# A change to a kernel

A Trainium2 kernel in raw Bass. Each change is traced through the code before it is run; then its result is given, and at the end why.

## The inputs

From the reference program:

~~~python
kernel_name = 'mk_hybrid_d2_jaxref_r8_b82ba6'
~~~

The reference program's inputs, by name, type and shape:

~~~text
L0_attn_a_x: float32 [4, 512, 256]
L0_attn_a_wq: float32 [256, 3072]
L0_attn_a_wkv_a: float32 [256, 128]
L0_attn_a_kv_norm_w: float32 [64]
L0_attn_a_wkv_b: float32 [64, 4096]
L0_attn_a_wo: float32 [2048, 256]
L0_attn_b_g_norm: float32 [256]
L0_attn_b_Wq: float32 [256, 2048]
L0_attn_b_Wkv: float32 [256, 256]
L0_attn_b_Wout: float32 [2048, 256]
L0_attn_b_g_out: float32 [256]
L0_ffn_weight: float32 [256, 256]
L0_ffn_scale: float32 [256]
L1_attn_a_Wq: float32 [256, 128]
L1_attn_a_Wk: float32 [256, 128]
L1_attn_a_Wv: float32 [256, 256]
L1_attn_a_Wg: float32 [256, 256]
L1_attn_a_Wgk1: float32 [256, 16]
L1_attn_a_Wgk2: float32 [16, 128]
L1_attn_a_bgk2: float32 [128]
L1_attn_a_norm_w: float32 [16]
L1_attn_a_Wo: float32 [256, 256]
L1_attn_b_lora_start_indices: int32 [4]
L1_attn_b_Wq: float32 [256, 256]
L1_attn_b_Aq: float32 [4, 16, 256]
L1_attn_b_Bq: float32 [4, 256, 16]
L1_attn_b_Wk: float32 [256, 256]
L1_attn_b_Ak: float32 [4, 16, 256]
L1_attn_b_Bk: float32 [4, 256, 16]
L1_attn_b_Wv: float32 [256, 256]
L1_attn_b_Av: float32 [4, 16, 256]
L1_attn_b_Bv: float32 [4, 256, 16]
L1_attn_b_Wo: float32 [256, 256]
L1_attn_b_Ao: float32 [4, 16, 256]
L1_attn_b_Bo: float32 [4, 256, 16]
L1_ffn_workspace: float32 [16, 256]
L1_ffn_compete_w: float32 [16, 256]
L1_ffn_compete_b: float32 [16]
L1_ffn_write_w: float32 [256, 256]
L1_ffn_write_b: float32 [256]
L1_ffn_in_proj_w: float32 [768, 256]
L1_ffn_in_proj_b: float32 [768]
L1_ffn_out_proj_w: float32 [256, 256]
L1_ffn_out_proj_b: float32 [256]
L1_ffn_ig_w: float32 [1, 256]
L1_ffn_ig_b: float32 [1]
L1_ffn_norm_pre_w: float32 [256]
L1_ffn_norm_post_w: float32 [256]
~~~

## The kernel

This version passes the check below. Parts that the changes do not touch are left out, as marked.

~~~python
from contextlib import ExitStack
import numpy as np
import concourse.bass as bass
from concourse import mybir
F32 = mybir.dt.float32
BF16 = mybir.dt.bfloat16
ALU = mybir.AluOpType
ACT = mybir.ActivationFunctionType
AX = mybir.AxisListType
P = 128
B, S, D = 4, 512, 256
TI = S // P
# ... lines 13 to 18 left out
CAUSAL_COLS = 2 * S + 2 * P
# ... lines 20 to 24 left out
    def sb(self, name, shape, dtype=F32):
        return self.ctx.enter_context(self.nc.sbuf_tensor(name, shape, dtype))
    def ps(self, name, shape, dtype=F32):
# ... lines 28 to 46 left out
MLA_H, MLA_DN, MLA_DR, MLA_R = 16, 128, 64, 64
MLA_SCALE = float((MLA_DN + MLA_DR) ** -0.5)
MLA_PAIRS = MLA_H // 2
# ... lines 50 to 66 left out
def lead_counts():
    filled, emptied, last = {}, {}, {}
    count = {"lead_by_v": 0, "lead_by_a": 0}
    for slot in sorted(LEAD_AT):
        for key, at in LEAD_AT[slot]:
# ... lines 72 to 74 left out
            emptied[key] = (who, count[who])
            last[(at,) + slot] = emptied[key]
    return filled, emptied, last
def first_rows(g, s, a, banks):
    x, ident, nh = g["x"], g["ident"], g["neg_half"]
    wq, wkv, kT, vx, qT, xnT = (g[n] for n in ("cos_wq", "cos_wkv", "cos_kT", "cos_vx", "cos_qT", "cos_xnT"))
# ... lines 81 to 90 left out
        last.then_inc(s["lead_xn"], 1)
    def scale_weights(dve, c):
        if c == 0:
# ... lines 94 to 100 stand in the diff
        src = banks[slot_of(key)]
        dve.wait_ge(s["lead_filled"], filled[key])
        if kind == "prod":
            dve.wait_ge(g["weights_loaded"], 16 * len(g["early_loads"]))
            dve.tensor_tensor(fy[:, 2 * part:2 * part + 2, :], src.rearrange("p (i d) -> p i d", i=2),
                              g["ffn_scale"][:, :].unsqueeze(1).to_broadcast([P, 2, D]),
                              ALU.mult).then_inc(s["lead_by_v"], 1)
# ... lines 108 to 114 stand in the diff
        dve.wait_ge(s["lead_norm"], 1)
        dve.tensor_scalar(t[:, 0, :], norm[:, :], FFN_EPS, FFN_EPS, ALU.max, ALU.add)
        dve.drain()
        dve.reciprocal(t[:, 2, :], t[:, 0, :])
# ... lines 119 to 126 left out
        dve.reciprocal(t[:, 6, :], t[:, 5, :])
# ... lines 128 to 152 left out
    def sum_queries(dve, u):
        dve.wait_ge(s["lead_q_sq"], u + 1)
        dve.tensor_reduce(qss[:, :], sq[:, :, :], AX.X, ALU.add)
        dve.drain()
        dve.tensor_scalar(qse[:, :], qss[:, :], 1e-12 / 256, None, ALU.add).then_inc(s["lead_q_var"], 1)
    def scale_queries(dve, u):
        dve.wait_ge(s["lead_q_rstd"], u + 1)
        if u >= 2:
            dve.wait_ge(s["lead_filled"], filled["turn", "q", u - 2])
        dve.tensor_tensor(qn[:, u % 2, :, :], raw[:, u % 2, :].rearrange("p (h c) -> p h c", h=4),
                          qrs[:, :].unsqueeze(2).to_broadcast([P, 4, P]), ALU.mult).then_inc(s["lead_qn"], 1)
# ... lines 164 to 167 left out
        at = (b, p)
# ... lines 169 to 211 left out
        at = (b, p)
# ... lines 213 to 225 left out
    def scalar(act, b, p):
        for key, at in LEAD_AT.get((b, p), ()):
# ... lines 228 to 232 left out
            if kind == "rows":
                dst = xnT[:, 0, part, :] if what == "l" else fT[:, part, :]
                act.activation(dst, src, ACT.Copy).then_inc(s["lead_by_a"], 1)
            elif kind == "keys":
                act.activation(kT[:, 0, :], src, ACT.Copy).then_inc(s["lead_by_a"], 1)
            elif kind == "turn":
                hq, i = divmod(part, TI)
                act.activation(qT[:, hq % 2, :, i * P:(i + 1) * P], src.rearrange("p (h t) -> p h t", h=4),
                               ACT.Copy).then_inc(s["lead_by_a"], 1)
# ... lines 242 to 250 left out
        if (b, p) == (1, 5):
            act.wait_ge(s["lead_by_v"], emptied["prod", "f", 1][1])
# ... lines 253 to 261 left out
    def free(pe, at, b, p):
        if (at, b, p) in last_in:
            name, n = last_in[at, b, p]
            pe.wait_ge(s[name], n)
    def tensor(pe, key, at):
        kind, what, part = key
# ... lines 268 to 272 left out
        elif kind == "prod":
            pe.wait_ge(g["weights_loaded"], 16 * len(g["early_loads"]))
            pe.wait_ge(s["lead_by_a"], emptied["rows", "f", 1][1])
            for i in range(2):
                for c in range(DC):
                    row = (2 * part + i) * P
                    last = pe.matmul(dst[:, i * D:(i + 1) * D], fT[:, c, row:row + P], g["ffn_w"][:, c, :],
                                     start=(c == 0), stop=(c == DC - 1))
        elif kind == "kv":
            pe.wait_ge(s["lead_scaled"], 1)
            pe.wait_ge(s["lead_by_a"], emptied["rows", "l", 1][1])
            for i in range(2):
                for c in range(DC):
                    row = (2 * part + i) * P
# ... lines 287 to 304 left out
def mla_attention(nc, g, w):
    with ExitStack() as ctx:
        k = Kit(nc, ctx)
        x, wap, wvo, ident, ident_b, mask_b = (g[n] for n in ("x", "wap", "wvo", "ident", "ident_b", "mask_b"))
# ... lines 309 to 328 left out
        rl = k.sb("rl", [P, 2, TI])
        rlw = k.sb("rlw", [P, TI, 2, MLA_R])
        rb = k.sb("rb", [P, S])
        probs = k.sb("probs", [P, 2, CAUSAL_COLS])
        probsT = k.sb("probsT", [P, 2, CAUSAL_COLS])
        onT = k.sb("onT", [P, MLA_PAIRS, S])
# ... lines 335 to 354 left out
        po = k.ps("po", [P, 512])
# ... lines 356 to 367 left out
        with nc.Block() as block:
            @block.sync
            def _(sp):
                sp.dma_start(x[:, 0:TI, :], w["x"][:, 0:TI, :]).then_inc(s["x0_loaded"], 16)
                sp.wait_ge(s["x0_loaded"], 16)
                sp.wait_ge(s["rows_loaded"], 64)
                sp.dma_start(wqT, w["mla_wqT"]).then_inc(s["fold_loaded"], 16)
                sp.dma_start(x[:, TI:, :], w["x"][:, TI:, :]).then_inc(s["xs_loaded"], 16)
                sp.dma_start(wo[:, :, :], w["mla_wo"]).then_inc(s["wo_loaded"], 16)
                for dst, src, done in g["early_loads"]:
                    sp.dma_start(dst, src).then_inc(done, 16)
            @block.vector
            def _(dve):
# ... lines 381 to 410 left out
                def keys_values(b, latent):
# ... lines 412 to 414 left out
                    kv, pe4 = kva[:, :, 0:MLA_R], kva[:, :, MLA_R:].rearrange("p i (q e r) -> p i q e r", q=2, e=2)
# ... lines 416 to 429 left out
                def scale_keys(b):
                    kv = kva[:, :, 0:MLA_R]
# ... lines 432 to 457 left out
                    dve.tensor_tensor(onT[:, m % MLA_PAIRS, :], po[:, :], rb[:, :], ALU.mult).then_inc(s["o_done"], 1)
# ... lines 459 to 483 left out
                for n in range(PAIRS):
# ... lines 485 to 495 left out
                    dve.reciprocal(rl[:, :, :], lsum[:, :, :]).then_inc(s["rl_ready"], 1)
# ... lines 497 to 510 left out
            def _(pool):
# ... lines 512 to 515 left out
                def widen_sums(m):
# ... lines 517 to 519 left out
                    pool.tensor_copy(rlw[:, :, :, :].rearrange("p q j r -> p j q r"),
                                     rl[:, :, :].unsqueeze(3).to_broadcast([P, 2, TI, MLA_R])).then_inc(s["rl_wide"], 1)
# ... lines 522 to 553 left out
            def _(act):
# ... lines 555 to 563 left out
                def copy_latent_queries(m):
                    act.wait_ge(s["qa_ready"], m + 1)
                    act.activation(qT[0:64, m % 2, 0, :], pq[0:64, :], ACT.Copy)
                    act.activation(qT[64:P, m % 2, 1, :], pq[64:P, :], ACT.Copy).then_inc(s["qa_copied"], 1)
                def copy_rows(b, c, src):
                    act.wait_ge(s["xt_ready"], 2 * b + c + 1)
                    act.activation(xnT[:, b % 2, c, :], src, ACT.Copy).then_inc(s["xnT_ready"], 1)
                def copy_keys(b, v, src):
                    act.wait_ge(s["kt_ready"], 2 * b + v + 1)
                    act.activation(kT[:, b % 2, v, :], src, ACT.Copy).then_inc(s["kT_ready"], 1)
                def copy_sums(m):
                    act.wait_ge(s["r_ready"], m + 1)
                    act.activation(rb[:, :], po[:, :], ACT.Copy).then_inc(s["r_copied"], 1)
                def exponents(n, j):
                    for qi in CAUSAL_ORDER:
                        if qi != 0:
                            act.wait_ge(s["max_ready"], 6 * n + 3 * j + CAUSAL_BANK[qi] + 1)
# ... lines 581 to 585 left out
                def copy_turned(n, j):
                    act.wait_ge(s["t_ready"], 6 * n + 3 * j + 1)
                    act.activation(probsT[:, j, 0:S], sc[:, j, 0:S], ACT.Copy).then_inc(s["pt_a"], 1)
                def copy_folded(part):
                    act.wait_ge(s["v_folded"], part + 1)
                    act.activation(wvo[:, 2 * part:2 * part + 2, :].rearrange("p a b -> p (a b)"), po[:, :],
                                   ACT.Copy).then_inc(s["wvo_ready"], 1)
# ... lines 593 to 617 left out
            def _(pe):
# ... lines 619 to 631 left out
                def fold_values(part):
                    pe.wait_ge(s["wo_loaded"], 32)
                    pe.wait_ge(s["o_done"], part + 1)
# ... lines 635 to 684 left out
                def turn_probs(n, j):
                    pe.wait_ge(s["e_ready"], 6 * n + 3 * j + 3)
                    for kjs in MLA_TURN_BANKS:
# ... lines 688 to 692 left out
                        last.then_inc(s["t_ready"], 1)
                def spread_sums(m):
# ... lines 695 to 698 left out
                    if m > 0:
                        pe.wait_ge(s["o_done"], m)
# ... lines 701 to 706 left out
                def attend(m):
# ... lines 708 to 716 left out
                    last.then_inc(s["o_ready"], 1)
                def project_outputs(b):
                    pe.wait_ge(s["o_done"], MLA_PAIRS * (b + 1))
                    if b + 1 < B:
                        pe.wait_ge(s["qa_copied"], MLA_PAIRS * (b + 1) + 2)
                    for half, y in enumerate((po, pq)):
                        for i in range(2):
                            for hp in range(MLA_PAIRS):
                                at = (2 * half + i) * P
                                last = pe.matmul(y[:, i * D:(i + 1) * D], onT[:, hp, at:at + P], wvo[:, hp, :],
                                                 start=(hp == 0), stop=(hp == MLA_PAIRS - 1))
                        last.then_inc(s["y_ready"], 1)
# ... lines 729 to 741 left out
                for n in range(PAIRS):
# ... lines 743 to 746 left out
                    if n + 1 < PAIRS:
                        pe.wait_ge(s["qa_copied"], n + 1)
                        if n > 0:
                            wait_for_piece(*divmod(n - 1, MLA_PAIRS))
# ... lines 751 to 771 left out
                    for key, at in LEAD_AT.get((b, p), ()):
                        if at == "pq":
                            pe.wait_ge(s["qa_copied"], n + 2)
                        else:
                            pe.wait_ge(s["o_done"], n)
                        lead["tensor"](pe, key, at)
                spread_sums(PAIRS - 1)
                attend(PAIRS - 1)
                project_outputs(B - 1)
        k.clear_sems()
# ... lines 782 to 787 stand in the diff
    if b == 0 and h < 3:
        return COS_OPENING + h
    return h + 5 if 3 <= h <= 10 else None
def cos_misc(b, h):
    pieces = []
    if b + 1 < B:
        pieces += {2: [("rows", "f", b + 1, 0)], 3: [("rows", "f", b + 1, 1)], 4: [("prod", "f", b + 1, 0)],
                   5: [("prod", "f", b + 1, 1)], 10: [("rows", "l", b + 1, 0)], 11: [("rows", "l", b + 1, 1)],
                   12: [("kv", "l", b + 1, 0)], 13: [("kv", "l", b + 1, 1)], 15: [("keys", "l", b + 1, 0)]}.get(h, [])
# ... lines 797 to 803 left out
    return pieces
def cos_ffn(kind, t):
# ... lines 806 to 812 stand in the diff
        for n in used:
            if holder[n] is not None:
                need[holder[n][0]] = max(holder[n][1], need.get(holder[n][0], 0))
        waits[key] = sorted(need.items())
        for who in set(by):
            count[who] += 1
        for n, who in zip(used, by):
            holder[n] = (who, count[who])
    def piece(key, at=7):
        who = "by_v" if key[0] in ("prod", "kv", "gla_z") else "by_a"
        banks[key] = at
        take(key, (at,), (who,))
        filled[key] = len(filled) + 1
        emptied[key] = count[who]
    def scores(b, h):
        for kj in range(TI):
            take(("scores", b, h, kj), (kj,), ("e_done",))
    def project(b, u, at=6):
        banks["project", b, u] = at
        take(("project", b, u), (at,), ("qn_ready",))
# ... lines 833 to 854 stand in the diff
        k = Kit(nc, ctx)
        x, ident, wq, wkv, wout, gout = (g[n] for n in ("x", "ident", "cos_wq", "cos_wkv", "cos_wout", "cos_gout"))
# ... lines 857 to 864 left out
        xnT, kT, vx, qT = (g["cos_" + n] for n in ("xnT", "kT", "vx", "qT"))
# ... lines 866 to 875 left out
        qss = k.sb("cos_qss", [P, 2, 4])
        qse = k.sb("cos_qse", [P, 2, 4])
# ... lines 878 to 886 stand in the diff
        rve, rrstd = k.sb("cos_rve", [P, TI]), k.sb("cos_rrstd", [P, TI])
        z1 = kk[0:GLA_LR, :, :].rearrange("p i c -> p (i c)")
# ... lines 889 to 900 stand in the diff
        order = []
        for b in range(B):
# ... lines 903 to 908 left out
        def unit(b, u):
            return b * COS_H + u - COS_OPENING
        def head(b, h):
            return b * COS_H + h
        with nc.Block() as block:
            @block.sync
# ... lines 915 to 920 stand in the diff
                    layer_norm_stats(dve, stats, mv, ve[:, :], [x[:, b * TI + i, :] for i in range(TI)], LN_EPS,
                                     s["var_ready"])
# ... lines 923 to 942 left out
                def empty(key):
                    kind, what, b, part = key
                    if kind not in ("prod", "kv", "gla_z"):
                        return
                    src = ps[:, banks[key], :]
                    dve.wait_ge(s["p_ready"], filled[key])
                    if kind == "gla_z":
                        dve.tensor_scalar(z, src, g["gla_bgk2"][:, 0:1], None, ALU.add).then_inc(s["by_v"], 1)
                        dve.drain()
                        dve.scalar_tensor_tensor(za[:, :], z, -1.0, z, ALU.mult, ALU.min).then_inc(s["za_ready"], 1)
                    elif kind == "prod":
                        if part == 0 and nth_ffn[what, b] > 0:
                            dve.wait_ge(s["n2_ready"], nth_ffn[what, b])
                        dve.tensor_tensor(fy[:, 2 * part:2 * part + 2, :], src.rearrange("p (i d) -> p i d", i=2),
                                          g["ffn_scale"][:, :].unsqueeze(1).to_broadcast([P, 2, D]),
                                          ALU.mult).then_inc(s["by_v"], 1)
# ... lines 959 to 965 stand in the diff
                    dve.tensor_scalar(t[:, 0, :], norm[:, :], FFN_EPS, FFN_EPS, ALU.max, ALU.add)
                    dve.drain()
                    dve.reciprocal(t[:, 2, :], t[:, 0, :])
# ... lines 969 to 976 left out
                    dve.reciprocal(t[:, 6, :], t[:, 5, :])
# ... lines 978 to 998 left out
                def sum_queries(b, u):
                    n = unit(b, u)
                    dve.wait_ge(s["q_sq"], n + 1)
                    dve.tensor_reduce(qss[:, n % 2, :], qsq[:, n % 2, :, :], AX.X, ALU.add)
                    dve.drain()
                    dve.tensor_scalar(qse[:, n % 2, :], qss[:, n % 2, :], 1e-12 / 256, None,
                                      ALU.add).then_inc(s["q_var"], 1)
                def scale_queries(b, u):
                    n = unit(b, u)
                    dve.wait_ge(s["q_rstd"], n + 1)
                    if n >= 2:
# ... lines 1010 to 1029 stand in the diff
                    dve.wait_ge(s["y_rstd"], b + 1)
                    for i in range(TI):
                        last = dve.tensor_scalar(yn[:, i, :], y[i], mv[:, i, 0:1], rstd[:, i:i + 1],
                                                 ALU.subtract, ALU.mult)
                    last.then_inc(s["y_done"], 1)
# ... lines 1035 to 1037 left out
                    dve.tensor_tensor(yn[:, :, :], yn[:, :, :], gout[:, :].unsqueeze(1).to_broadcast([P, TI, D]),
# ... lines 1039 to 1042 left out
                def recurrent_rows():
                    dve.wait_ge(s["rec_rstd"], 1)
                    dve.wait_ge(s["p_ready"], filled["rows", "l", B - 1, 1])
                    for i in range(TI):
# ... lines 1047 to 1054 stand in the diff
                        normalise(b, h)
                        if h == 8 and b + 1 < B:
                            finish_ffn("f", b + 1)
                        for key in cos_misc(b, h):
                            empty(key)
# ... lines 1060 to 1080 left out
                        if b >= 1:
                            if h == 3:
                                row_stats(b - 1)
                            elif h == 4:
# ... lines 1085 to 1098 stand in the diff
                def invert(kind, b):
                    pool.wait_ge(s["var_ready"], nth[kind, b] + 1)
                    pool.tensor_tensor(rstd[:, :], ve[:, :], nh[:, 0:TI], ALU.pow).then_inc(s["rstd_ready"], 1)
# ... lines 1102 to 1114 left out
                for b in range(B):
                    for h in range(COS_H):
# ... lines 1117 to 1140 left out
                    pool.wait_ge(s["y_var"], b + 1)
                    pool.tensor_tensor(rstd[:, :], ve[:, :], nh[:, 0:TI], ALU.pow).then_inc(s["y_rstd"], 1)
            @block.scalar
            def _(act):
                def empty(key):
                    kind, what, b, part = key
                    if kind in ("prod", "kv", "gla_z"):
                        return
                    src = ps[:, banks[key], :]
                    act.wait_ge(s["p_ready"], filled[key])
                    if kind == "gla_rows":
                        act.activation(xnT[:, 0, part, :], src, ACT.Copy).then_inc(s["by_a"], 1)
                    elif kind == "gla_z1":
                        act.activation(z1, src[0:GLA_LR, :], ACT.Copy).then_inc(s["by_a"], 1)
                    elif kind == "gla_q":
                        act.activation(rec["qT"][:, 0, :], src, ACT.Copy, scale=GLA_SCALE).then_inc(s["by_a"], 1)
                    elif kind == "gla_k":
                        act.activation(rec["kT"][:, 0, :], src, ACT.Copy).then_inc(s["by_a"], 1)
                    elif kind == "gla_v":
                        act.activation(rec["vT"][:, 0, part, :], src, ACT.Copy).then_inc(s["by_a"], 1)
                    elif kind == "rows":
                        dst = xnT[:, b % 2, part, :] if what == "l" else fT[:, part, :]
                        act.activation(dst, src, ACT.Copy).then_inc(s["by_a"], 1)
                    elif kind == "keys":
                        act.activation(kT[:, b % 2, :], src, ACT.Copy).then_inc(s["by_a"], 1)
                    elif kind == "turn":
                        hq, i = divmod(part, TI)
                        act.activation(qT[:, hq % 2, :, i * P:(i + 1) * P], src.rearrange("p (h t) -> p h t", h=4),
                                       ACT.Copy).then_inc(s["by_a"], 1)
                def square(b, u):
                    n = unit(b, u)
                    act.wait_ge(s["q_ready"], n + 1)
                    if n >= 2:
                        act.wait_ge(s["q_var"], n - 1)
                    act.activation(qsq[:, n % 2, :, :].rearrange("p h c -> p (h c)"),
                                   ps[:, banks["project", b, u], :], ACT.Square).then_inc(s["q_sq"], 1)
                def squares(what, b):
                    act.wait_ge(s["by_v"], emptied["prod", what, b, 1])
# ... lines 1179 to 1186 left out
                def exponents(b, h):
                    n = head(b, h)
                    for kj in range(TI):
                        act.wait_ge(s["s_ready"], TI * n + kj + 1)
# ... lines 1191 to 1200 stand in the diff
                        if h + 1 < COS_H:
                            exponents(b, h + 1)
                        u = cos_unit(b, h)
                        if u is not None:
                            square(b, u)
                            empty(("turn", "q", b, u))
                        for key in cos_misc(b, h):
                            empty(key)
# ... lines 1209 to 1222 left out
                        if b >= 1:
                            if h == 10:
# ... lines 1225 to 1237 stand in the diff
                def free(key):
                    for name, n in waits[key]:
                        pe.wait_ge(s[name], n)
                def fill(key):
                    kind, what, b, part = key
                    dst = ps[:, banks[key], :]
                    free(key)
                    if kind == "gla_rows":
                        pe.wait_ge(s["rec_xn"], 1)
                        for i in range(TI):
                            last = pe.transpose(dst[:, i * P:(i + 1) * P], xn[:, i, part * P:(part + 1) * P], ident[:, :])
                    elif kind == "gla_z":
                        pe.wait_ge(s["by_a"], emptied["gla_z1", "r", 0, 0])
                        last = pe.matmul(dst, g["gla_wgk2"][:, :], z1, start=True, stop=True)
                    elif kind in ("gla_z1", "gla_q", "gla_k", "gla_v"):
                        pe.wait_ge(g["late_loaded"], LOADED)
                        pe.wait_ge(s["by_a"], emptied["gla_rows", "r", 0, 1])
# ... lines 1255 to 1263 left out
                    elif kind == "prod":
                        pe.wait_ge(s["by_a"], emptied["rows", what, b, 1])
# ... lines 1266 to 1270 left out
                    elif kind == "kv":
                        pe.wait_ge(s["by_a"], emptied["rows", "l", b, 1])
# ... lines 1273 to 1277 left out
                    elif kind == "keys":
                        pe.wait_ge(s["kn_ready"], b)
                        for i in range(TI):
                            last = pe.transpose(dst[:, i * P:(i + 1) * P], kn[:, i, :], ident[:, :])
                    elif kind == "turn":
                        n = unit(b, part)
                        pe.wait_ge(s["qn_ready"], n + 1)
                        for h in range(4):
                            last = pe.transpose(dst[:, h * P:(h + 1) * P], qn[:, n % 2, h, :], ident[:, :])
                    last.then_inc(s["p_ready"], 1)
                def project(b, u):
                    hq, i = divmod(u, TI)
                    free(("project", b, u))
                    if u == 0:
                        pe.wait_ge(s["by_a"], emptied["rows", "l", b, 1])
# ... lines 1293 to 1296 left out
                def scores(b, h):
                    hq = h // 4
                    if h == 0 and b > 0:
                        pe.wait_ge(s["by_a"], emptied["keys", "l", b, 0])
                    if h % 4 == 0 and (b > 0 or h > 0):
                        pe.wait_ge(s["by_a"], emptied["turn", "q", b, TI * hq + TI - 1])
                    for kj in range(TI):
# ... lines 1304 to 1342 stand in the diff
                        if u is not None:
                            project(b, u)
                        attend(b, h)
                        if u is not None:
                            fill(("turn", "q", b, u))
                        for key in cos_misc(b, h):
# ... lines 1349 to 1362 stand in the diff
GLA_H, GLA_DK, GLA_DV, GLA_LR = 16, 8, 16, 16
GLA_SCALE = float(GLA_DK ** -0.5)
# ... lines 1365 to 1374 left out
def gla_pieces(t):
    b, p = divmod(t, GLA_PAIRS)
    before = {1: (("ms", b - 1, 0),), 5: (("y", b - 1, 0),), 6: (("y", b - 1, 1),)}
    ahead = {2: (("turn", b + 1, 0), ("turn", b + 1, 1)), 3: (("z1", b + 1, 0), ("q", b + 1, 0)),
# ... lines 1379 to 1384 left out
def gla_plan():
    holder = [None] * 8
    banks, waits, filled, emptied = {}, {}, {}, {}
    count = {"emptied_v": 0, "emptied_a": 0}
    def take(key, used, freed):
        need = {}
        for n in used:
            if holder[n] is not None:
                need[holder[n][0]] = max(holder[n][1], need.get(holder[n][0], 0))
            holder[n] = freed
        waits[key] = sorted(need.items())
    def piece(key, at):
        who = "emptied_v" if key[0] in GLA_BY_VECTOR else "emptied_a"
        count[who] += 1
        banks[key], filled[key], emptied[key] = at, len(filled) + 1, count[who]
        take(key, (at,), (who, count[who]))
    for n, key in enumerate(GLA_OPENING):
        piece(key, GLA_OPENING_BANKS[n % len(GLA_OPENING_BANKS)])
    turn = 0
# ... lines 1404 to 1415 left out
def gated_linear_attention(nc, g, count, loads, loaded):
    with ExitStack() as ctx:
        k = Kit(nc, ctx)
        x, ident = g["x"], g["ident"]
# ... lines 1420 to 1444 left out
        ps = k.ps("gla_ps", [P, 8, 512])
# ... lines 1446 to 1453 left out
        with nc.Block() as block:
            @block.sync
            def _(sp):
                for dst, src, done in loads:
                    sp.dma_start(dst, src).then_inc(done, 16)
                sp.wait_ge(loaded, 16 * len(loads))
# ... lines 1460 to 1609 left out
            def _(act):
                def copy(key, dst, scale=1.0):
                    act.wait_ge(s["filled"], filled[key])
                    act.activation(dst, bank(key), ACT.Copy, scale=scale).then_inc(s["emptied_a"], 1)
                def normalise_rows(b):
                    act.wait_ge(s["shift_ready"], b)
                    if b > 1:
                        act.wait_ge(s["filled"], filled["turn", b - 1, 1])
# ... lines 1618 to 1654 left out
                def project(b, p):
# ... lines 1656 to 1659 left out
                    elif p == 3:
                        act.wait_ge(s["filled"], filled["z1", b, 0])
                        act.activation(z1[:, :], bank(("z1", b, 0))[0:GLA_LR, :], ACT.Copy).then_inc(s["emptied_a"], 1)
# ... lines 1663 to 1699 left out
            def _(pe):
                def free(key):
                    for name, n in waits[key]:
                        pe.wait_ge(s[name], n)
# ... lines 1704 to 1709 left out
                def fill(key):
# ... lines 1711 to 1720 left out
                    elif kind == "ffn_prod":
                        pe.wait_ge(s["emptied_a"], emptied["ffn_rows", B - 1, 1])
                        for i in range(2):
                            row = (2 * part + i) * P
# ... lines 1725 to 1735 left out
                    elif kind == "y":
                        pe.wait_ge(s["ogT_ready"], 2 * b + 2)
                        for i in range(2):
                            row = (2 * part + i) * P
# ... lines 1740 to 1763 left out
                def sums(t):
# ... lines 1765 to 1814 left out
def workspace_programs(k, g, slots, ps, tag, early, out=None, free=None, hooks={}):
    x, ident = g["x"], g["ident"]
# ... lines 1817 to 1827 left out
    rows = shared("rows", [P, S])
# ... lines 1829 to 2127 left out
    def by_tensor(pe):
# ... lines 2129 to 2131 left out
        def turn(r, b):
# ... lines 2133 to 2281 left out
LORA_H = 16
# ... lines 2283 to 2297 left out
    last = B * LORA_GROUPS - 1
# ... lines 2299 to 2318 left out
        at = it // LORA_GROUPS + 2
# ... lines 2320 to 2338 left out
def lora_plan():
# ... lines 2340 to 2344 left out
    count = {"emptied_v": 0, "emptied_a": 0, "max_done": 0, "exp_done": 0}
    def take(key, used, by):
        need = {}
        for n in used:
            if holder[n] is not None:
                need[holder[n][0]] = max(holder[n][1], need.get(holder[n][0], 0))
        waits[key] = sorted(need.items())
        for n, who in zip(used, by):
            holder[n] = (who, count[who] + 1)
        for who in set(by):
            count[who] += 1
    def pieces(listed, given=None):
        at = 0
        for position, piece in enumerate(listed):
# ... lines 2359 to 2392 left out
def lora_programs(k, g, room, ps, x_before, hooks):
    x, ident, ident_b, mask_b, rope = (g[n] for n in ("x", "ident", "ident_b", "mask_b", "lora_rope"))
# ... lines 2395 to 2403 left out
    at = 0
# ... lines 2405 to 2417 left out
    at = 0
# ... lines 2419 to 2427 left out
    rl = k.sb("lora_rl", [P, 2, TI, 4])
    on = held["on"].rearrange("p (b i h c) -> p b i h c", b=2, i=TI, h=LORA_H)
    onT = held["onT"].rearrange("p (c s) -> p c s", c=DC)
# ... lines 2431 to 2438 left out
        half = LORA_HD // 2
# ... lines 2440 to 2447 left out
        for kind in range(2):
# ... lines 2449 to 2495 left out
    def by_vector(dve):
        def empty(piece):
            if piece[0] not in LORA_BY_VECTOR:
                return
            kind, b, part = piece
            at = banks[piece]
            src = ps[:, at, :]
            dve.wait_ge(s["filled"], filled[piece])
            if kind == "fold":
                dst = wqk[:, :, :, :] if part == "qk" else wvo[:, b % 2, :, :, :]
                dve.tensor_tensor(dst, ps[:, at:at + 2, :].rearrange("p c (n d) -> p c n d", n=2),
                                  g["lora_w" + part][:, :, :, :], ALU.add).then_inc(s["emptied_v"], 1)
            elif kind == "shift":
                dve.tensor_copy(qT2[:, :], src).then_inc(s["emptied_v"], 1)
            elif kind == "out":
                rows = src.rearrange("p (i h s) -> p i h s", i=TI, h=4)
                h = 4 * (b % LORA_GROUPS)
                dve.reciprocal(rl[:, b % 2, :, :], rows[:, :, :, LORA_HD])
                dve.drain()
                dve.tensor_tensor(on[:, b // LORA_GROUPS % 2, :, h:h + 4, :], rows[:, :, :, 0:LORA_HD],
                                  rl[:, b % 2, :, :].unsqueeze(3).to_broadcast([P, TI, 4, LORA_HD]),
                                  ALU.mult).then_inc(s["emptied_v"], 1)
            elif kind == "y":
                xi = x[:, b * TI + 2 * part:b * TI + 2 * part + 2, :]
                dve.tensor_tensor(xi, src.rearrange("p (i d) -> p i d", i=2), xi,
                                  ALU.add).then_inc(s["emptied_v"], 1)
# ... lines 2522 to 2592 left out
    def by_scalar(act):
        def empty(piece):
            if piece[0] in LORA_BY_VECTOR:
                return
            kind, b, part = piece
            src = ps[:, banks[piece], :]
            act.wait_ge(s["filled"], filled[piece])
            if kind == "rows":
                act.activation(xnT[:, part, :], src, ACT.Copy).then_inc(s["emptied_a"], 1)
            elif kind == "qk":
                act.activation(raw[:, part, :], src, ACT.Copy).then_inc(s["emptied_a"], 1)
            elif kind == "v":
                act.activation(v[:, b % 2, 2 * part:2 * part + 2, :, 0:LORA_HD]
                               .rearrange("p i h c -> p (i h) c"),
                               src.rearrange("p (m c) -> p m c", c=LORA_HD),
                               ACT.Copy).then_inc(s["emptied_a"], 1)
            elif kind == "turn":
                dst = qT[:, :] if part == "q" else kT[:, b % 2, :]
                act.activation(dst, src, ACT.Copy).then_inc(s["emptied_a"], 1)
            elif kind == "attend":
                if b > 0:
                    act.wait_ge(s["filled"], filled["out", b - 1, None])
                act.activation(outT[:, :], src, ACT.Copy).then_inc(s["emptied_a"], 1)
            elif kind == "on":
                act.activation(onT[:, part, :], src, ACT.Copy).then_inc(s["emptied_a"], 1)
# ... lines 2618 to 2624 left out
        for piece in LORA_OPENING:
# ... lines 2626 to 2632 left out
    def by_tensor(pe):
        def free(key):
            for name, n in waits[key]:
                pe.wait_ge(s[name], n)
# ... lines 2637 to 2639 left out
        def fill(piece):
# ... lines 2641 to 2661 left out
            elif kind == "v":
# ... lines 2663 to 2666 left out
                for i in range(2):
                    for c in range(DC):
                        row = (2 * part + i) * P
# ... lines 2670 to 2689 left out
            elif kind == "attend":
# ... lines 2691 to 2694 left out
                for kj in range(TI):
                    if kj < TI - 1:
                        pe.wait_ge(s["masked"], LORA_UNITS * b + 2 * kj + 2)
                        pe.wait_ge(s["exp_done"], LORA_UNITS * b + 2 * kj + 2)
# ... lines 2699 to 2703 left out
            elif kind == "out":
                pe.wait_ge(s["emptied_a"], emptied["attend", b, None])
# ... lines 2706 to 2713 left out
            elif kind == "y":
                pe.wait_ge(s["emptied_a"], emptied["on", b, 1])
                for i in range(2):
                    for c in range(DC):
                        row = (2 * part + i) * P
# ... lines 2719 to 2721 left out
        def products(it, u):
# ... lines 2723 to 2725 left out
            if n <= LAST:
                free(("scores", n, u))
                if u == 0:
                    pe.wait_ge(s["emptied_a"], emptied["turn", n, "k"])
# ... lines 2730 to 2736 left out
            for qi, kj, col, w in chunk:
# ... lines 2738 to 2742 left out
                if t >= 0:
# ... lines 2744 to 2748 left out
                    if (qi, kj, col, w) == chunk[-1]:
                        turned.then_inc(s["t_ready"], 1)
# ... lines 2751 to 2756 left out
        for piece in LORA_OPENING:
# ... lines 2758 to 2774 left out
        ps = k.ps("tail_ps", [P, 8, 512])
# ... lines 2776 to 2931 left out
    at = {n: i["L1_attn_b_A" + n].reshape(LORA_ROWS, DC, P) for n in "qkvo"}
# ... lines 2933 to 2941 left out
def build(nc, w, out, stages=None):
    with ExitStack() as ctx:
        k = Kit(nc, ctx)
        g = {"x": k.sb("x", [P, NT, D]), "ident": k.sb("ident", [P, P]),
# ... lines 2946 to 2950 left out
        def hold(names, loaded):
            for n in names:
                g[n] = k.sb(n, list(w[n].shape), w[n].dtype)
            return [(g[n][tuple(slice(None) for _ in w[n].shape)], w[n], loaded) for n in names]
        g["lead_room"] = k.sb("lead_room", [P, 2 * 4 * S + 2 * DC * S])
# ... lines 2956 to 2962 stand in the diff
            m = Kit(nc, mla_ctx)
            g["wap"] = m.sb("wap", [P, DC, MLA_PAIRS, 2, P])
# ... lines 2965 to 2972 left out
        last = ["ws_start", "ws_cw", "ws_cb", "ws_write", "ws_write_b", "ws_wq", "ws_wk", "ws_wv", "ws_in_b", "ws_out",
                "ws_out_b", "ws_pre", "ws_post", "lora_wqk", "lora_wvo", "lora_a", "lora_b", "lora_starts", "lora_rope",
                "lora_row", "lora_batch"]
# ... lines 2976 to 2993 left out
~~~

## The check

Each version is built for the chip and then run in the instruction-level simulator with its race detector on. The run must end, and the outputs must be finite and agree with the reference within bounds. A version can fail by a data race, a semaphore race, a deadlock, NaN or inf, wrong values, a read of memory that it has not written, or a refusal by the build. The simulator fills memory that was never written with NaN and refuses most reads of bytes that still belong to an earlier tile.

## Change 1, to the kernel above

~~~diff
--- before.py
+++ after.py
@@ -94,7 +94,6 @@
             dve.wait_ge(g["weights_loaded"], 16 * len(g["early_loads"]))
             for n in range(DC):
                 dve.tensor_scalar(wkv[:, n, :], wkv[:, n, :], g["cos_g"][:, n:n + 1], None, ALU.mult)
-            dve.memset(vx[:, :, :, COS_D:], 1.0)
         dve.tensor_scalar(wq[:, c, :], wq[:, c, :], g["cos_g"][:, c:c + 1], None, ALU.mult).then_inc(s["lead_scaled"], 1)
     def empty_v(dve, key):
         kind, _, part = key
@@ -108,7 +107,7 @@
         else:
             kv = src.rearrange("p (i c) -> p i c", i=2)
             dve.tensor_copy(kk[:, 2 * part:2 * part + 2, :], kv[:, :, 0:P])
-            dve.tensor_copy(vx[:, 0, 2 * part:2 * part + 2, 0:COS_D], kv[:, :, P:]).then_inc(s["lead_by_v"], 1)
+            dve.tensor_copy(vx[:, 0, 2 * part:2 * part + 2, :], kv[:, :, P:]).then_inc(s["lead_by_v"], 1)
     def slot_of(key):
         return [at for slot in LEAD_AT for k2, at in LEAD_AT[slot] if k2 == key][0]
     def finish_ffn(dve):
@@ -782,6 +781,8 @@
 FFN_EPS = 1e-7
 COS_H, COS_D = 16, 128
 COS_SCALE = 16.0
+COS_QUARTER = P // 4
+COS_SPREAD = ("spread_0", "spread_1")
 COS_AHEAD = 8
 COS_OPENING = LEAD_UNITS
 def cos_unit(b, h):
@@ -806,7 +807,7 @@
     return [("rows", kind, t, 0), ("rows", kind, t, 1), ("prod", kind, t, 0), ("prod", kind, t, 1)]
 def cos_plan():
     holder = [None] * 8
-    count = {n: 0 for n in ("e_done", "o_done", "qn_ready", "by_a", "by_v", "ta_done", "td_done", "y_done")}
+    count = {n: 0 for n in ("e_done", "l_done", "o_done", "qn_ready", "by_a", "by_v", "y_done")}
     waits, filled, emptied, banks = {}, {}, {}, {}
     def take(key, used, by):
         need = {}
@@ -833,22 +834,25 @@
     for b in range(B):
         scores(b, 0)
         for h in range(COS_H):
+            take(("lengths", b, h), (5,), ("l_done",))
             if h + 1 < COS_H:
                 scores(b, h + 1)
             u = cos_unit(b, h)
             if u is not None:
                 project(b, u)
-            take(("attend", b, h), (4, 5), ("o_done", "o_done"))
+            take(("attend", b, h), (4,), ("o_done",))
             if u is not None:
                 piece(("turn", "q", b, u))
             for key in cos_misc(b, h):
                 piece(key)
         take(("outputs", b), (4, 5), ("y_done", "y_done"))
         for n in range(2 * TI):
-            take(("on", b, n), (2 * (n % 2), 2 * (n % 2) + 1), ("ta_done", "td_done"))
             if b + 1 < B:
                 project(b + 1, n)
-                piece(("turn", "q", b + 1, n))
+                if n > 0:
+                    piece(("turn", "q", b + 1, n - 1))
+        if b + 1 < B:
+            piece(("turn", "q", b + 1, 2 * TI - 1))
     return waits, filled, emptied, banks
 def cosine_attention(nc, g, loads):
     with ExitStack() as ctx:
@@ -878,9 +882,12 @@
         qrs = k.sb("cos_qrs", [P, 2, 4])
         qn = k.sb("cos_qn", [P, 2, 4, P])
         probs = k.sb("cos_probs", [P, 2, TI, S])
-        rl = k.sb("cos_rl", [P, 2, TI])
-        on = k.sb("cos_on", [P, TI, COS_H, P])
-        onT = k.sb("cos_onT", [P, 2, COS_H // 2, P])
+        rb = k.sb("cos_rb", [P, 2, S])
+        row = nc.dram_tensor("cos_row", (2, S), F32, kind="Internal").ap()
+        sums, sums2 = k.sb("cos_sums", [P, S]), k.sb("cos_sums2", [P, S])
+        rl = k.sb("cos_rl", [P, 2, P])
+        onT = k.sb("cos_onT", [P, COS_H, S])
+        ones = k.sb("cos_ones", [P, COS_QUARTER])
         yn = fy
         rec = g["gla"]
         rstats, rmv = k.sb("cos_rstats", [P, TI, 6]), k.sb("cos_rmv", [P, TI, 2])
@@ -889,12 +896,11 @@
         z = kn[:, :, :].rearrange("p i c -> p (i c)")
         za = k.sb("cos_za", [P, S])
         ps = k.ps("cos_ps", [P, 8, 512])
-        po = ps[:, 4:6, 0:2 * (COS_D + 1)].rearrange("p a (q c) -> p a q c", c=COS_D + 1)
         y = [ps[:, 4 + i // 2, (i % 2) * D:(i % 2 + 1) * D] for i in range(TI)]
         waits, filled, emptied, banks = cos_plan()
         names = ("var_ready", "rstd_ready", "xn_ready", "var2_ready", "rstd2_ready", "k_var", "k_rstd",
                  "kn_ready", "q_ready", "q_sq", "q_var", "q_rstd", "qn_ready", "p_ready", "by_a", "by_v", "s_ready",
-                 "e_done", "o_ready", "o_done", "t_ready", "ta_done", "td_done", "y_ready", "y_var", "y_rstd", "y_done",
+                 "e_done", "sum_ready", "l_ready", "l_done", "row_written", "spread_0", "spread_1", "o_ready", "o_done", "y_ready", "y_var", "y_rstd", "y_done",
                  "n2_ready", "norm_ready", "tanh_ready", "rec_var", "rec_rstd", "rec_xn", "za_ready", "ln_ready", "lg_ready")
         s = {n: k.sem("cos_" + n) for n in names}
         LOADED = 16 * len(loads)
@@ -915,6 +921,15 @@
             def _(sp):
                 for dst, src, done in loads:
                     sp.dma_start(dst, src).then_inc(done, 16)
+                for n in range(B * COS_H):
+                    sp.wait_ge(s["l_done"], n + 1)
+                    if n >= 2:
+                        sp.wait_ge(s["o_done"], n - 1)
+                    sp.dma_start(row[n % 2, :].rearrange("(i c) -> i c", c=P), rl[0:P:COS_QUARTER, n % 2, :])\
+                      .then_inc(s["row_written"], 16)
+                    sp.wait_ge(s["row_written"], 16 * (n + 1))
+                    sp.dma_start(rb[:, n % 2, :], row[n % 2, :].unsqueeze(0).to_broadcast([P, S]))\
+                      .then_inc(s[COS_SPREAD[n % 2]], 16)
             @block.vector
             def _(dve):
                 def row_stats(b):
@@ -959,7 +974,7 @@
                     else:
                         kv = src.rearrange("p (i c) -> p i c", i=2)
                         dve.tensor_copy(kk[:, 2 * part:2 * part + 2, :], kv[:, :, 0:P])
-                        dve.tensor_copy(vx[:, b % 2, 2 * part:2 * part + 2, 0:COS_D], kv[:, :, P:]).then_inc(s["by_v"], 1)
+                        dve.tensor_copy(vx[:, b % 2, 2 * part:2 * part + 2, :], kv[:, :, P:]).then_inc(s["by_v"], 1)
                 def finish_ffn(what, b):
                     n = nth_ffn[what, b]
                     dve.wait_ge(s["norm_ready"], n + 1)
@@ -1010,20 +1025,25 @@
                         dve.wait_ge(s["p_ready"], filled[("turn", "q") + divmod(n - 2 + COS_OPENING, COS_H)])
                     dve.tensor_tensor(qn[:, n % 2, :, :], ps[:, banks["project", b, u], :].rearrange("p (h c) -> p h c", h=4),
                                       qrs[:, n % 2, :].unsqueeze(2).to_broadcast([P, 4, P]), ALU.mult).then_inc(s["qn_ready"], 1)
+                def sum_tiles(b, h):
+                    n = head(b, h)
+                    dve.wait_ge(s["e_done"], TI * n + 2)
+                    dve.tensor_tensor(sums[:, :], probs[:, n % 2, 0, :], probs[:, n % 2, 1, :], ALU.add)
+                    dve.wait_ge(s["e_done"], TI * n + 4)
+                    dve.tensor_tensor(sums2[:, :], probs[:, n % 2, 2, :], probs[:, n % 2, 3, :], ALU.add)
+                    dve.drain()
+                    dve.tensor_tensor(sums[:, :], sums[:, :], sums2[:, :], ALU.add).then_inc(s["sum_ready"], 1)
+                def invert_lengths(b, h):
+                    n = head(b, h)
+                    dve.wait_ge(s["l_ready"], n + 1)
+                    dve.reciprocal(rl[:, n % 2, :], ps[:, 5, (n % 2) * P:(n % 2 + 1) * P]).then_inc(s["l_done"], 1)
                 def normalise(b, h):
+                    dve.wait_ge(s["o_ready"], head(b, h) + 1)
+                    if h == 0 and b > 0:
+                        dve.wait_ge(s["y_ready"], b)
                     n = head(b, h)
-                    dve.wait_ge(s["o_ready"], n + 1)
-                    if h == 0 and b > 0:
-                        dve.wait_ge(s["t_ready"], 2 * TI * b)
-                    dve.reciprocal(rl[:, n % 2, :].rearrange("p (a q) -> p a q", a=2), po[:, :, :, COS_D])
-                    dve.drain()
-                    dve.tensor_tensor(on[:, :, h, :].rearrange("p (a q) c -> p a q c", a=2), po[:, :, :, 0:COS_D],
-                                      rl[:, n % 2, :].rearrange("p (a q) -> p a q", a=2).unsqueeze(3)
-                                      .to_broadcast([P, 2, 2, COS_D]), ALU.mult).then_inc(s["o_done"], 1)
-                def copy_outputs(b, n):
-                    dve.wait_ge(s["t_ready"], 2 * TI * b + n + 1)
-                    dve.tensor_copy(onT[:, n % 2, 4:8, :].rearrange("p a t -> p (a t)"),
-                                    ps[:, 2 * (n % 2) + 1, :]).then_inc(s["td_done"], 1)
+                    dve.wait_ge(s[COS_SPREAD[n % 2]], 16 * (n // 2 + 1))
+                    dve.tensor_tensor(onT[:, h, :], ps[:, 4, :], rb[:, n % 2, :], ALU.mult).then_inc(s["o_done"], 1)
                 def add_outputs(b):
                     dve.wait_ge(s["y_ready"], b + 1)
                     layer_norm_stats(dve, stats, mv, ve[:, :], y, LN_EPS, s["y_var"])
@@ -1047,8 +1067,14 @@
                         last = dve.tensor_scalar(xn[:, i, :], x[:, i, :], rmv[:, i, 0:1], rrstd[:, i:i + 1],
                                                  ALU.subtract, ALU.mult)
                     last.then_inc(s["rec_xn"], 1)
+                dve.memset(ones[:, :], 1.0)
+                dve.drain()
                 for b in range(B):
+                    sum_tiles(b, 0)
                     for h in range(COS_H):
+                        invert_lengths(b, h)
+                        if h + 1 < COS_H:
+                            sum_tiles(b, h + 1)
                         if cos_unit(b, h) is not None:
                             sum_queries(b, cos_unit(b, h))
                             scale_queries(b, cos_unit(b, h))
@@ -1085,14 +1111,10 @@
                                 norm_rows("g", b - 1)
                             elif h == 12:
                                 finish_ffn("g", b - 1)
-                    for n in range(2 * TI):
-                        copy_outputs(b, n)
-                        if n > 0 and b + 1 < B:
-                            sum_queries(b + 1, n - 1)
-                            scale_queries(b + 1, n - 1)
                     if b + 1 < B:
-                        sum_queries(b + 1, 2 * TI - 1)
-                        scale_queries(b + 1, 2 * TI - 1)
+                        for n in range(2 * TI):
+                            sum_queries(b + 1, n)
+                            scale_queries(b + 1, n)
                     add_outputs(b)
             @block.gpsimd
             def _(pool):
@@ -1191,10 +1213,6 @@
                         if n >= 2 and kj == 0:
                             act.wait_ge(s["o_ready"], n - 1)
                         act.activation(probs[:, n % 2, kj, :], ps[:, kj, :], ACT.Exp).then_inc(s["e_done"], 1)
-                def copy_outputs(b, n):
-                    act.wait_ge(s["t_ready"], 2 * TI * b + n + 1)
-                    act.activation(onT[:, n % 2, 0:4, :].rearrange("p a t -> p (a t)"), ps[:, 2 * (n % 2), :],
-                                   ACT.Copy).then_inc(s["ta_done"], 1)
                 for b in range(B):
                     exponents(b, 0)
                     for h in range(COS_H):
@@ -1225,13 +1243,11 @@
                                 squares("g", b - 1)
                             elif h == 11:
                                 tanh("g", b - 1)
-                    for n in range(2 * TI):
-                        copy_outputs(b, n)
-                        if n > 0 and b + 1 < B:
-                            square(b + 1, n - 1)
-                            empty(("turn", "q", b + 1, n - 1))
                     if b + 1 < B:
-                        square(b + 1, 2 * TI - 1)
+                        for n in range(2 * TI):
+                            square(b + 1, n)
+                            if n > 0:
+                                empty(("turn", "q", b + 1, n - 1))
                         empty(("turn", "q", b + 1, 2 * TI - 1))
             @block.tensor
             def _(pe):
@@ -1304,39 +1320,38 @@
                         free(("scores", b, h, kj))
                         pe.matmul(ps[:, kj, :], kT[:, b % 2, kj * P:(kj + 1) * P], qT[:, hq % 2, h % 4, :],
                                   start=True, stop=True).then_inc(s["s_ready"], 1)
+                def lengths(b, h):
+                    n = head(b, h)
+                    free(("lengths", b, h))
+                    pe.wait_ge(s["sum_ready"], n + 1)
+                    for i in range(TI):
+                        last = pe.matmul(ps[COS_QUARTER * i:COS_QUARTER * (i + 1), 5, (n % 2) * P:(n % 2 + 1) * P], ones[:, :],
+                                         sums[:, i * P:(i + 1) * P], start=True, stop=True)
+                    last.then_inc(s["l_ready"], 1)
                 def attend(b, h):
                     n = head(b, h)
                     free(("attend", b, h))
                     pe.wait_ge(s["e_done"], TI * n + TI)
-                    for qi in range(TI):
-                        for kj in range(TI):
-                            last = pe.matmul(po[:, qi // 2, qi % 2, :], probs[:, n % 2, kj, qi * P:(qi + 1) * P],
-                                             vx[:, b % 2, kj, :], start=(kj == 0), stop=(kj == TI - 1))
+                    for kj in range(TI):
+                        last = pe.matmul(ps[:, 4, :], vx[:, b % 2, kj, :], probs[:, n % 2, kj, :],
+                                         start=(kj == 0), stop=(kj == TI - 1))
                     last.then_inc(s["o_ready"], 1)
-                def turn_outputs(b, n):
-                    i, half = divmod(n, 2)
-                    free(("on", b, n))
-                    pe.wait_ge(s["o_done"], head(b, COS_H))
-                    for a in range(8):
-                        last = pe.transpose(ps[:, 2 * (n % 2) + a // 4, (a % 4) * P:(a % 4 + 1) * P],
-                                            on[:, i, 8 * half + a, :], ident[:, :])
-                    last.then_inc(s["t_ready"], 1)
                 def project_outputs(b, n):
                     i, half = divmod(n, 2)
                     if n == 0:
                         free(("outputs", b))
                         if b == 0:
                             pe.wait_ge(g["late_loaded"], LOADED)
-                    pe.wait_ge(s["ta_done"], 2 * TI * b + n + 1)
-                    pe.wait_ge(s["td_done"], 2 * TI * b + n + 1)
-                    for a in range(8):
-                        last = pe.matmul(y[i], onT[:, n % 2, a, :], wout[:, 8 * half + a, :],
-                                         start=(half == 0 and a == 0), stop=(half == 1 and a == 7))
+                        pe.wait_ge(s["o_done"], head(b, COS_H))
+                    for a in range(8 * half, 8 * half + 8):
+                        last = pe.matmul(y[i], onT[:, a, i * P:(i + 1) * P], wout[:, a, :],
+                                         start=(a == 0), stop=(a + 1 == COS_H))
                     if n == 2 * TI - 1:
                         last.then_inc(s["y_ready"], 1)
                 for b in range(B):
                     scores(b, 0)
                     for h in range(COS_H):
+                        lengths(b, h)
                         if h + 1 < COS_H:
                             scores(b, h + 1)
                         u = cos_unit(b, h)
@@ -1349,14 +1364,11 @@
                             fill(key)
                     more = b + 1 < B
                     for n in range(2 * TI):
-                        turn_outputs(b, n)
-                        if n > 0:
-                            project_outputs(b, n - 1)
-                            if more:
-                                fill(("turn", "q", b + 1, n - 1))
                         if more:
                             project(b + 1, n)
-                    project_outputs(b, 2 * TI - 1)
+                        project_outputs(b, n)
+                        if more and n > 0:
+                            fill(("turn", "q", b + 1, n - 1))
                     if more:
                         fill(("turn", "q", b + 1, 2 * TI - 1))
         k.clear_sems()
@@ -2956,7 +2968,7 @@
         g["cos_qT"] = g["lead_room"][:, 0:8 * S].rearrange("p (n h s) -> p n h s", n=2, h=4)
         g["cos_xnT"] = g["lead_room"][:, 8 * S:12 * S].rearrange("p (n c s) -> p n c s", n=2, c=DC)
         g["cos_kT"] = k.sb("cos_kT", [P, 2, S])
-        g["cos_vx"] = k.sb("cos_vx", [P, 2, TI, COS_D + 1])
+        g["cos_vx"] = k.sb("cos_vx", [P, 2, TI, COS_D])
         early = ["ffn_w", "ffn_scale", "cos_g", "cos_wq", "cos_wkv"]
         g["early_loads"] = hold(early, g["weights_loaded"])
         with ExitStack() as mla_ctx:
~~~

### Trace

1. The hunks, in order.
- `scale_weights`: the ones memset of `vx[..., COS_D:]` goes.
- Lead `empty_v`: the copy fills all of `vx[:, 0, ...]`.
- Constants `COS_QUARTER` = 32 and `COS_SPREAD`.
- `cos_plan`: counters `l_done` in, `ta_done`/`td_done` out; `lengths` takes bank 5, `attend` bank 4 only; the `on` pieces on banks 0-3 go; the batch-end turns shift by one.
- Buffers: old `rl`, `on`, `onT` out; `rb`, DRAM `row`, `sums`, `sums2`, new `rl`, `onT [P,16,512]`, `ones` in; view `po` out.
- Semaphores: three out, six in.
- Sync: two DMAs per head.
- Vector: `sum_tiles`, `invert_lengths`, new `normalise`; `copy_outputs` out.
- Scalar: `copy_outputs` out.
- Tensor: `lengths`, transposed `attend`, new `project_outputs`; `turn_outputs` out.
- `cos_vx` narrows from 129 to 128.

2. Algebra. `probs[:, n%2, kj, :]` is keys by queries. `attend` computes `vx.T @ probs`, which is D by queries, [128,512] fp32, exactly one bank. `start=(kj == 0)` and `stop` at 3 form one group. The old ones column supplied the sum over keys; now `sums` adds the four kj tiles per key partition and the `ones` matmul adds across the 128 partitions. That is the same sum. `wout[:, a, :]` meets `onT[:, a, i*P:(i+1)*P]` with D on partitions, as the transposed `on` did before. The algebra agrees.

3. Is the `lengths` matmul legal? Stationary `ones` is [128,32], moving `sums` slice is [128,128], output is [32,128] on partitions 32i. Starts are 0, 32, 64, 96. The Trainium skill's TensorE page says the output's start partition picks the column tile and allows these four. Each `start=True` clears bits only in its own quadrant of bank 5, by the PSUM page, and none accumulates over another matmul. The four together write all 128 partitions, so the full-height `reciprocal` reads written data. Closed.

4. Row layout. For tile i, partition 32i holds the 128 reciprocals. `rl[0:P:COS_QUARTER, n % 2, :]` is [4,128], and `row[n%2,:]` viewed as `(i c)` with c=128 is [4,128]. Query i*128+c lands at `row[i*128+c]`. The broadcast then gives [128,512], matching `ps[:, 4, :]`. The partition step sits in dim 0 and this is a DMA, so the compute-engine step rule does not apply.

5. Do the DMAs race? For n=0: SP waits `l_done` 1, writes `row[0]`, waits `row_written` 16, then loads `rb[:,0]` and increments `spread_0`. For n=2: `o_done` >= 1 means `normalise` 0 ran, and that waited `spread_0` >= 16, so `row[0]` has been read and `rb[:,0]` consumed. For n=63: `o_done` >= 62 covers head 61, the same parity. `normalise` n waits `16 * (n // 2 + 1)`: n=63 gives 512, and `spread_1` gets 32 increments of 16. Two in-flight DMAs never share a spread semaphore, because the next of one parity is issued only after the earlier wait passed. `row_written` is awaited after each DMA. The RAW through DRAM is held by the full completion count.

6. Is `rl[:, n%2, :]` overwritten while its DMA reads? `invert_lengths` n follows `normalise` n-2 on the vector queue; that waited for spread n-2, issued after `row_written` n-2. Ordered.

7. `sums` and `sums2`. The first add needs `e_done` >= 4n+2, the second 4n+4; scalar increments are one per kj in FIFO order. `dve.drain()` stands before the final add reads both. Could `sum_tiles(n+1)` overwrite `sums` under the matmul? `invert_lengths` n waits `l_ready` >= n+1 before it. At a batch edge, `invert_lengths(b,15)` precedes `sum_tiles(b+1,0)`. `ones` is set and drained before the first `sum_ready`. Closed.

8. `probs` has a new reader, the vector engine. `exponents` n waits `o_ready` >= n-1 before rewriting `probs[:, n%2]`. Does that cover `sum_tiles` n-2? On the tensor queue `lengths` n-2 waits `sum_ready` >= n-1 and precedes `attend` n-2, whose last matmul supplies that `o_ready`. The vector reads are therefore finished. Closed through the tensor engine.

9. Bank 5. `lengths` n waits `l_done` n, so no write meets the reciprocal's read in that bank. `outputs` b takes (4,5), waiting `o_done` and `l_done` 16(b+1). `lengths(b+1,0)` then inherits `y_done` b+1, incremented on the last tensor_scalar reading `y`. Bank 4: `attend` n waits `o_done` n, and `attend(b+1,0)` waits `y_done` too. In project_outputs the start at a=0 for `y[1]` clears bits in bank 4 after `y[0]` finished at n=1; data stays. No broken group.

10. Deadlock in steady state? Tensor: lengths n, scores n+1, project, attend n, turn. Vector: invert n, sums n+1, queries, normalise n. Sums n+1 needs exponents n+1, which need scores n+1 and `o_ready` n, i.e. attend n-1, all before attend n. Attend n needs normalise n-1, earlier on the vector queue. Normalise n needs SP's spread n, which needs `l_done` n+1 and `o_done` n-1. Head 4 at h=3: turn 7 must be emptied; if unit 7 is before h=3, scalar has emptied it, and `LEAD_UNITS` is not printed. By `b*COS_H+u` with an h<3 opening run up to unit 7, it is 5, so unit 7 falls at h=2. No cycle.

11. Deadlock at batch end? Tensor: project 0, outputs 0, project 1 (needs qn of 0), outputs 1, turn 0, project 2 (qn of 1), outputs 2, turn 1. Scalar: square 0, square 1, empty 0, square 2, empty 1. Vector: queries 0 to 7 in order; scaling 2 waits turn 0, already filled. The plan's order is project n then turn n-1, equal to the issue order, so `filled` numbers match `p_ready`. The last turn 7 comes after the loop in plan, tensor and scalar alike. Outputs 0 waits `o_done` 16(b+1), supplied by `normalise(b,15)` before any batch-end query work, and project 0 before it needs only an earlier `qn_ready` and an earlier `by_a`. No cycle.

12. `onT` reuse: `normalise(b,0)` waits `y_ready` >= b, when all output matmuls of b-1 are complete. kv of b+1 rewrites `vx[(b+1)%2]`, last read by attend of batch b-1, which the vector engine has awaited through `o_ready`. `normalise` has one PSUM input and one SBUF input, which is legal.

13. Space: out go `on` 32768, `onT` 8192, `rl` 32, `vx` 32 bytes, 41024 in all. In come `onT` 32768, `rb` 4096, `sums` pair 4096, `rl` 1024, `ones` 128, 42112 in all. Growth is 1088 bytes per partition; the total cannot be formed. No local `row` inside the tensor `fill` shadows the sync function's closure. Unseen readers of `vx` or `po` cannot be checked.

14. No fault is found. The riskiest new access is the vector read of `probs` against the next exponentials, closed by `pe.wait_ge(s["sum_ready"], n + 1)` ahead of `attend`. The remaining risks are the 1088-byte growth and the builder's acceptance of column tile 96. The expectation is a pass.

Verdict before the run: it passes the check (chance of passing: 83 in 100).

### Result

The version passed the check. It also gave the right result on a Trainium2 chip.

## Why change 1 passed

A near version failed with a data race:

~~~text
PsumBankConflict: PSUM bank conflict (core 0): PE WRITE(cos_ps) and the earlier PE WRITE(cos_ps) both use PSUM bank 5, partitions 0-31, and nothing orders them: the earlier instruction is PE instruction #2017 and engine PE is only synchronized with PE instructions through #2012. PSUM collision: two Tensor Engine matmuls from different row tiles (stationary operands at SBUF partitions 0 and 32, tiling mode 32x128) write the same PSUM bank quadrant (partitions 0-127 and 0-127) without ordering. The PE array runs different row tiles of one tiling mode concurrently; on trn2 this is NRT error 1004 (PSUM_COLLISION) at 4 or more fp32 columns per matmul and silently wrong sums at 1-2 columns.
[cut]
~~~

From that version to this one (the hunks that bear on the fault; 6 others are left out):

~~~diff
--- before.py
+++ after.py
@@ -882,9 +883,10 @@
         qn = k.sb("cos_qn", [P, 2, 4, P])
         probs = k.sb("cos_probs", [P, 2, TI, S])
-        rb = k.sb("cos_rb", [P, S])
-        sums, sums2 = k.sb("cos_sums", [P, 2, S]), k.sb("cos_sums2", [P, S])
-        rl = k.sb("cos_rl", [P, P])
+        rb = k.sb("cos_rb", [P, 2, S])
+        row = nc.dram_tensor("cos_row", (2, S), F32, kind="Internal").ap()
+        sums, sums2 = k.sb("cos_sums", [P, S]), k.sb("cos_sums2", [P, S])
+        rl = k.sb("cos_rl", [P, 2, P])
         onT = k.sb("cos_onT", [P, COS_H, S])
-        ones, share = k.sb("cos_ones", [P, COS_QUARTER]), k.sb("cos_share", [P, P])
+        ones = k.sb("cos_ones", [P, COS_QUARTER])
         yn = fy
         rec = g["gla"]
@@ -920,4 +922,13 @@
                 for dst, src, done in loads:
                     sp.dma_start(dst, src).then_inc(done, 16)
+                for n in range(B * COS_H):
+                    sp.wait_ge(s["l_done"], n + 1)
+                    if n >= 2:
+                        sp.wait_ge(s["o_done"], n - 1)
+                    sp.dma_start(row[n % 2, :].rearrange("(i c) -> i c", c=P), rl[0:P:COS_QUARTER, n % 2, :])\
+                      .then_inc(s["row_written"], 16)
+                    sp.wait_ge(s["row_written"], 16 * (n + 1))
+                    sp.dma_start(rb[:, n % 2, :], row[n % 2, :].unsqueeze(0).to_broadcast([P, S]))\
+                      .then_inc(s[COS_SPREAD[n % 2]], 16)
             @block.vector
             def _(dve):
@@ -1018,20 +1029,20 @@
                     n = head(b, h)
                     dve.wait_ge(s["e_done"], TI * n + 2)
-                    dve.tensor_tensor(sums[:, n % 2, :], probs[:, n % 2, 0, :], probs[:, n % 2, 1, :], ALU.add)
+                    dve.tensor_tensor(sums[:, :], probs[:, n % 2, 0, :], probs[:, n % 2, 1, :], ALU.add)
                     dve.wait_ge(s["e_done"], TI * n + 4)
                     dve.tensor_tensor(sums2[:, :], probs[:, n % 2, 2, :], probs[:, n % 2, 3, :], ALU.add)
                     dve.drain()
-                    dve.tensor_tensor(sums[:, n % 2, :], sums[:, n % 2, :], sums2[:, :], ALU.add).then_inc(s["sum_ready"], 1)
+                    dve.tensor_tensor(sums[:, :], sums[:, :], sums2[:, :], ALU.add).then_inc(s["sum_ready"], 1)
                 def invert_lengths(b, h):
                     n = head(b, h)
                     dve.wait_ge(s["l_ready"], n + 1)
-                    dve.reciprocal(rl[:, :], ps[:, 5, 0:P]).then_inc(s["l_done"], 1)
+                    dve.reciprocal(rl[:, n % 2, :], ps[:, 5, (n % 2) * P:(n % 2 + 1) * P]).then_inc(s["l_done"], 1)
                 def normalise(b, h):
                     dve.wait_ge(s["o_ready"], head(b, h) + 1)
                     if h == 0 and b > 0:
                         dve.wait_ge(s["y_ready"], b)
-                    dve.tensor_copy(rb[:, :], ps[:, 5, :])
-                    dve.drain()
-                    dve.tensor_tensor(onT[:, h, :], ps[:, 4, :], rb[:, :], ALU.mult).then_inc(s["o_done"], 1)
+                    n = head(b, h)
+                    dve.wait_ge(s[COS_SPREAD[n % 2]], 16 * (n // 2 + 1))
+                    dve.tensor_tensor(onT[:, h, :], ps[:, 4, :], rb[:, n % 2, :], ALU.mult).then_inc(s["o_done"], 1)
                 def add_outputs(b):
                     dve.wait_ge(s["y_ready"], b + 1)
@@ -1318,24 +1326,14 @@
                     pe.wait_ge(s["sum_ready"], n + 1)
                     for i in range(TI):
-                        last = pe.matmul(ps[COS_QUARTER * i:COS_QUARTER * (i + 1), 5, 0:P], ones[:, :],
-                                         sums[:, n % 2, i * P:(i + 1) * P], start=True, stop=True)
+                        last = pe.matmul(ps[COS_QUARTER * i:COS_QUARTER * (i + 1), 5, (n % 2) * P:(n % 2 + 1) * P], ones[:, :],
+                                         sums[:, i * P:(i + 1) * P], start=True, stop=True)
                     last.then_inc(s["l_ready"], 1)
-                def spread_lengths(b, h):
-                    pe.wait_ge(s["l_done"], head(b, h) + 1)
-                    for i in range(TI):
-                        rows = slice(COS_QUARTER * i, COS_QUARTER * (i + 1))
-                        last = pe.matmul(ps[:, 5, i * P:(i + 1) * P], share[rows, :], rl[rows, :], start=True, stop=True)
-                    return last
                 def attend(b, h):
                     n = head(b, h)
                     free(("attend", b, h))
                     pe.wait_ge(s["e_done"], TI * n + TI)
-                    if h + 1 < COS_H:
-                        spread_lengths(b, h)
                     for kj in range(TI):
                         last = pe.matmul(ps[:, 4, :], vx[:, b % 2, kj, :], probs[:, n % 2, kj, :],
                                          start=(kj == 0), stop=(kj == TI - 1))
-                    if h + 1 == COS_H:
-                        last = spread_lengths(b, h)
                     last.then_inc(s["o_ready"], 1)
                 def project_outputs(b, n):
~~~

The easiest place to break is bank 5, where four matmuls of one head write with no wait between them. They stay legal because `pe.matmul(ps[COS_QUARTER * i:COS_QUARTER * (i + 1), 5, (n % 2) * P:(n % 2 + 1) * P], ones[:, :], sums[:, i * P:(i + 1) * P], start=True, stop=True)` contracts all 128 partitions. The outputs go to four different column tiles, each in its own quadrant.

The near version also had `spread_lengths`, whose `share[rows, :]` and `rl[rows, :]` start at partitions 0, 32, 64 and 96. Each of those matmuls wrote all partitions of bank 5. The message names stationary operands at partitions 0 and 32 in mode 32x128, so the pair is likely its i = 0 and i = 1.

The deciding rule stands in the message and in the Trainium skill's PSUM page: different row tiles of one tiling mode may not write one bank quadrant unordered, and disjoint columns do not help.

This version spreads the row by DMA through `row` into `rb`. There `sp.wait_ge(s["row_written"], 16 * (n + 1))` orders the DRAM read after the write, and `dve.wait_ge(s[COS_SPREAD[n % 2]], 16 * (n // 2 + 1))` orders the multiply after the load.

The trace in hindsight. The forecast was right. Step 3 decided most: full-height operands, four column tiles in separate quadrants. It asked about column tiles and has-written bits but left out the row-tile rule, which the near version broke; its own fact that `ones` is [128,32] closes that too. Steps 5 and 6 close the DMA path, and step 8 the reuse of `probs`. The recount holds: 512 at head 63, 32 increments per parity, and 42112 − 41024 = 1088 bytes. Step 10 inferred 5 for `LEAD_UNITS`, and step 13 rested on unseen readers of `vx` and `po` and on an unformed space total. The result settles the space doubt, the acceptance of column tile 96 and the absence of a deadlock.

To carry over. When a change adds small matmuls that share a PSUM bank, compare the start partitions of their stationary operands as well as those of their outputs: different row tiles of one tiling mode writing one bank quadrant need ordering, while full-height operands with outputs in separate quadrants do not collide.
